# A change to a kernel

A Trainium2 kernel in raw Bass. Each change is traced through the code before it is run; then its result is given, and at the end why.

## The inputs

From the reference program:

~~~python
kernel_name = 'mk_adj_preln_d1_adj_r2_2ffb13'
_drawn_inputs = setup_inputs
def setup_inputs(seed: int=0):
    np.random.seed(seed)
    _w = jnp.asarray
    def _rec_inputs():
        import jax
        import jax.numpy as jnp
        _gk = jax.random.key(seed)
        x = -0.0001538 + 1 * jax.random.normal(jax.random.fold_in(_gk, 1), (64, 128, 384), jnp.float32)
        _a = jax.random.bernoulli(jax.random.fold_in(_gk, 2), 0.125, (64, 128, 128))
        _af = _a.astype(jnp.float32)
        _af = _af * jax.random.uniform(jax.random.fold_in(_gk, 3), (64, 128, 128), jnp.float32, 0.05, 0.999992)
        adj = _af
        return (x, adj)
    x, adj = _rec_inputs()
    def _L0_gnn_setup():
        import jax, jax.numpy as jnp
        import numpy as np
        B, N, D, H = (8, 512, 384, 12)
        HD = D // H
        def _split_heads(x):
            b, n, _ = x.shape
            return x.reshape(b, n, H, HD).transpose(0, 2, 1, 3)
        key = jax.random.key(seed)
        ks = jax.random.split(key, 10)
        input_graph = jax.random.normal(ks[0], (B, N, D), dtype=jnp.float32)
        u = jax.random.uniform(ks[1], (B, N, N), dtype=jnp.float32)
        keep = jax.random.uniform(ks[2], (B, N, N)) < 0.15
        adj = jnp.where(keep, u, 0.0)
        s = 1.0 / np.sqrt(D)
        Wq = jax.random.normal(ks[3], (D, D), dtype=jnp.float32) * s
        bq = jnp.zeros((D,), dtype=jnp.float32)
        Wk = jax.random.normal(ks[4], (D, D), dtype=jnp.float32) * s
        bk = jnp.zeros((D,), dtype=jnp.float32)
        Wv = jax.random.normal(ks[5], (D, D), dtype=jnp.float32) * s
        bv = jnp.zeros((D,), dtype=jnp.float32)
        beta = jnp.asarray(0.1, dtype=jnp.float32)
        return {'input_graph': input_graph, 'adj': adj, 'Wq': Wq, 'bq': bq, 'Wk': Wk, 'bk': bk, 'Wv': Wv, 'bv': bv, 'beta': beta}
    _L0_gnn_all = _L0_gnn_setup()
    _L0_gnn_in = {k: v for k, v in _L0_gnn_all.items() if k in ('Wq', 'bq', 'Wk', 'bk', 'Wv', 'bv', 'beta')}
    del _L0_gnn_all
    return {'x': x, 'adj': adj, 'L0_gnn_Wq': _L0_gnn_in['Wq'], 'L0_gnn_bq': _L0_gnn_in['bq'], 'L0_gnn_Wk': _L0_gnn_in['Wk'], 'L0_gnn_bk': _L0_gnn_in['bk'], 'L0_gnn_Wv': _L0_gnn_in['Wv'], 'L0_gnn_bv': _L0_gnn_in['bv'], 'L0_gnn_beta': _L0_gnn_in['beta']}
def setup_inputs(seed=0):
    import zlib
    import numpy as np
    out = dict(_drawn_inputs(seed))
    spreads = {'L0_gnn_bq': (0.0, 0.8), 'L0_gnn_bk': (0.0, 0.8), 'L0_gnn_bv': (0.0, 0.1)}
    factors = {}
    for name, (base, spread) in spreads.items():
        noise = np.random.default_rng([zlib.crc32(name.encode()), seed]).standard_normal(out[name].shape)
        drawn = base * np.exp(spread * noise) if base else spread * noise
        out[name] = jnp.asarray(drawn.astype(out[name].dtype))
    for name, factor in factors.items():
        out[name] = (out[name] * factor).astype(out[name].dtype)
    return out
~~~

## The kernel

This version passes the check below. Lines that stand in the diff are not repeated here, as marked.

~~~python
from contextlib import ExitStack
import concourse.bass as bass
from concourse import mybir
F32 = mybir.dt.float32
F32R = mybir.dt.float32r
ALU = mybir.AluOpType
ACT = mybir.ActivationFunctionType
AX = mybir.AxisListType
HEADS = 12
GROUP = 4
EPS = 1e-5
# ... lines 12 to 19 stand in the diff
    P = 128
    KC = D // P
    HC = P // HD
    NG = B // GROUP
    SCALE = float(HD) ** -0.5
    assert N == P and D % P == 0 and P % HD == 0 and KC == 3 and HC == 4 and NG == 16
    FIRST_LOOP, LAST_LOOP = 2, NG - 3
    x_v = x.rearrange("(g s) t d -> t g s d", s=GROUP)
    adj_v = adj.rearrange("(g s) q k -> q g s k", s=GROUP)
    with ExitStack() as ctx:
        def sb(name, shape, dt=F32):
            return ctx.enter_context(nc.sbuf_tensor(name, shape, dt))
        def pb(name, shape):
            return ctx.enter_context(nc.psum_tensor(name, shape, F32))
        def sem(name):
            return ctx.enter_context(nc.semaphore(name))
        w_raw = sb("w_raw", [P, KC, 3 * D])
        w_hi = sb("w_hi", [P, KC, 3 * D], F32R)
        w_lo = sb("w_lo", [P, KC, 3 * D], F32R)
        ident = sb("ident", [P, P])
        bq_raw = sb("bq_raw", [P, KC])
        bq_scaled = sb("bq_scaled", [P, KC])
        bk_col = sb("bk_col", [P, KC])
        bv_rows = sb("bv_rows", [P, D])
        beta_col = sb("beta_col", [P, 1])
        minus_half = sb("minus_half", [P, 1])
        eps_col = sb("eps_col", [P, 1])
        x_ring = sb("x_ring", [P, RING * GROUP * D])
        bn6 = sb("bn6", [P, GROUP, 6])
        meanvar = sb("meanvar", [P, GROUP, 2])
        var_eps = sb("var_eps", [P, GROUP])
        rstd = sb("rstd", [P, GROUP])
        xhat = sb("xhat", [P, GROUP, D])
        h_hi = [sb(f"h_hi{i}", [P, KC, GROUP * N], F32R) for i in range(2)]
# ... lines 54 to 60 stand in the diff
        negmax = sb("negmax", [P, 2, HEADS])
        rowsum = sb("rowsum", [P, 2, HEADS])
        rinv = sb("rinv", [P, HEADS])
        probsT = sb("probsT", [P, KC, HC * N])
        outT = sb("outT", [P, D])
        y = sb("y", [P, 2, D])
# ... lines 67 to 73 stand in the diff
        consts_set = sem("consts_set")
        w_hi_ready, w_lo_ready = sem("w_hi_ready"), sem("w_lo_ready")
        bq_ready = sem("bq_ready")
        x_loaded = [sem(f"x_loaded{i}") for i in range(2)]
        adj_loaded = [sem(f"adj_loaded{i}") for i in range(2)]
        bn6_ready, stats_ready, eps_added, rstd_ready = sem("bn6_ready"), sem("stats_ready"), sem("eps_added"), sem("rstd_ready")
        xhat_ready, hT_in_psum = sem("xhat_ready"), sem("hT_in_psum")
        h_hi_stored, h_lo_stored = sem("h_hi_stored"), sem("h_lo_stored")
        qk_in_psum, qk_stored = sem("qk_in_psum"), sem("qk_stored")
        mask_ready, bias_ready = sem("mask_ready"), sem("bias_ready")
        v_in_psum, v_stored = sem("v_in_psum"), sem("v_stored")
        scores_in_psum, masked, negmax_ready = sem("scores_in_psum"), sem("masked"), sem("negmax_ready")
# ... lines 86 to 93 stand in the diff
            def __init__(self, i, off, s):
                self.i, self.off, self.s = i, off, s
# ... lines 96 to 112 stand in the diff
                return 2 * self.i + (self.off + d)
            def pairs(self, d):
                return self.i + ((self.off + d) // 2 + 1)
            def units(self, u):
                return 12 * self.i + (QK_UNITS * self.off + u)
# ... lines 118 to 129 stand in the diff
                    body(Slot(n // 2, n % 2, s))
            with eng.Fori(FIRST_LOOP // 2, (LAST_LOOP + 1) // 2) as i:
                for off in range(2):
                    for s in range(GROUP):
                        body(Slot(i, off, s))
# ... lines 135 to 141 stand in the diff
            sp.dma_start(x_ring[:, 0:GROUP * D].rearrange("p (s d) -> p s d", s=GROUP), x_v[:, 0, :, :]).then_inc(x_loaded[0], 16)
            for c, w in enumerate((wq, wk, wv)):
                sp.dma_start(w_raw[:, :, c * D:(c + 1) * D], w.rearrange("(k p) n -> p k n", p=P)).then_inc(w_loaded[c], 16)
            with nc.allow_non_contiguous_dma(reason="bias columns, once"):
                sp.dma_start(bq_raw[:, :], bq.rearrange("(m p) -> p m", p=P)).then_inc(const_loaded, 16)
# ... lines 147 to 169 stand in the diff
        @block.gpsimd
        def _(pool):
            nc.gpsimd.memset(minus_half[:, :], -0.5).then_inc(consts_set, 1)
            nc.gpsimd.memset(eps_col[:, :], EPS).then_inc(consts_set, 1)
            nc.gpsimd.memset(ident[:, :], 0.0).then_inc(ident_zeroed, 1)
            pool.wait_ge(ident_zeroed, 1)
# ... lines 176 to 195 stand in the diff
            def weights_high(c):
                act.wait_ge(w_loaded[c], 16)
# ... lines 198 to 253 stand in the diff
                    nc.scalar.mul(bq_scaled[:, :], bq_raw[:, :], SCALE).then_inc(bq_ready, 1)
                    act.wait_ge(bq_ready, 1)
            slots(act, slot)
        @block.vector
        def _(dve):
            def weights_low(c):
# ... lines 260 to 271 stand in the diff
                    dve.wait_ge(hT_in_psum, z.t - 3)
                nc.vector.tensor_scalar(xhat[:, z.s, :], x_ring[:, bass.ds(z.ring(1, z.s), D)], meanvar[:, z.s, 0:1],
                                        rstd[:, z.s:z.s + 1], ALU.subtract, ALU.mult).then_inc(xhat_ready, 1)
            def low_part(z):
                hs = slice(z.s * N, (z.s + 1) * N)
                dve.wait_ge(h_hi_stored, z.t + 1)
# ... lines 278 to 357 stand in the diff
            pe.wait_ge(ident_ready, 1)
# ... lines 359 to 488 stand in the diff
    import numpy as _np
    import concourse.bacc as _bacc
    from concourse import mybir as _mybir
    from concourse.bass_utils import run_bass_kernel_spmd as _run
    nc = _bacc.Bacc("TRN2", target_bir_lowering=False, num_devices=1)
    arrays, args = {}, []
    for name in _INS:
        a = _np.ascontiguousarray(inputs[name])
        if a.ndim == 0:
            a = a.reshape(1)
        arrays[f"in_{name}_dram"] = a
        args.append(nc.dram_tensor(f"in_{name}_dram", a.shape, _mybir.dt.from_np(a.dtype), kind="ExternalInput").ap())
    out = nc.dram_tensor("out_0_dram", inputs["x"].shape, _mybir.dt.from_np(_np.dtype("float32")), kind="ExternalOutput").ap()
    gnn_attention(nc, *args, out)
    r = _run(nc, [arrays], core_ids=[0])
    return r.results[0]["out_0_dram"]
~~~

## The check

Each version is built for the chip and then run in the instruction-level simulator with its race detector on. The run must end, and the outputs must be finite and agree with the reference within bounds. A version can fail by a data race, a semaphore race, a deadlock, NaN or inf, wrong values, a read of memory that it has not written, or a refusal by the build. The simulator fills memory that was never written with NaN and refuses most reads of bytes that still belong to an earlier tile.

## Change 1, to the kernel above

~~~diff
--- before.py
+++ after.py
@@ -12,8 +12,10 @@
 MASKED = -9.0e15
 RING = 4
 QK_UNITS = 6
-UNIT_A = [0, 2, 4, 5]
-UNIT_B = [1, 3]
+STRETCH_1 = [[(0, 0, 5)], [(1, 4, 9)], [(3, 0, 5)], [(4, 5, 9)]]
+STRETCH_2 = [[(0, 5, 9), (1, 0, 4)], [(2, 0, 9)], [(3, 5, 9), (4, 0, 5)], [(5, 0, 9)]]
+STORE_1 = [[], [1], [2], [4]]
+STORE_2 = [[0], [], [3], [5]]
 def gnn_attention(nc, x, adj, wq, bq, wk, bk, wv, bv, beta, out):
     B, N, D = x.shape
     HD = D // HEADS
@@ -54,7 +56,7 @@
         h_lo = [sb(f"h_lo{i}", [P, KC, GROUP * N], F32R) for i in range(2)]
         qk = [sb(f"qk{i}", [P, QK_UNITS, GROUP * N]) for i in range(2)]
         adj_in = [sb(f"adj_in{i}", [P, GROUP, N]) for i in range(2)]
-        mask_term = sb("mask_term", [P, GROUP, N])
+        mask_term = sb("mask_term", [P, N])
         bias = [sb(f"bias{i}", [P, GROUP, N]) for i in range(2)]
         probs = sb("probs", [P, 2, HC, KC, N])
         v = sb("v", [P, 2, D])
@@ -67,7 +69,8 @@
         S_ps = pb("S_ps", [P, HC, 512])
         PT_ps = pb("PT_ps", [P, 2, 512])
         G_ps = pb("G_ps", [P, 2, 512])
-        outT_ps = S_ps[:, 0, 0:D]
+        v_ps = S_ps[:, 1, 0:D]
+        outT_ps = PT_ps[:, 1, 0:D]
         out_ps = PT_ps[:, 1, 0:D]
         w_loaded, const_loaded = [sem(f"w_loaded{c}") for c in range(3)], sem("const_loaded")
         ident_zeroed, ident_ready = sem("ident_zeroed"), sem("ident_ready")
@@ -86,8 +89,7 @@
         probs_ready = [sem(f"probs_ready{m}") for m in range(KC)]
         pT_in_psum = [sem(f"pT_in_psum{m}") for m in range(KC)]
         pT_stored = [sem(f"pT_stored{m}") for m in range(KC)]
-        pv_done = [sem(f"pv_done{m}") for m in range(KC)]
-        outT_stored, out_in_psum = sem("outT_stored"), sem("out_in_psum")
+        pv_done, outT_stored, out_in_psum = sem("pv_done"), sem("outT_stored"), sem("out_in_psum")
         rinv_ready, normalised, y_ready = sem("rinv_ready"), sem("normalised"), sem("y_ready")
         out_written = [sem(f"out_written{i}") for i in range(2)]
         class Slot:
@@ -96,17 +98,18 @@
                 self.static = isinstance(i, int)
                 n = 2 * i + off if self.static else FIRST_LOOP
                 self.T = -1 <= n <= NG - 2
+                self.L = self.T and not (n == NG - 2 and s == GROUP - 1) and not (n == -1 and s < GROUP - 1)
                 self.P = 0 <= n <= NG - 1
                 self.A = 1 <= n <= NG
-                self.O = 0 <= 4 * (n - 1) + s - 1 < B
+                self.E = 0 <= 4 * (n - 1) + s - 1 < B
+                self.O = 0 <= 4 * (n - 1) + s - 2 < B
                 self.par = off % 2
                 self.t = self.count(1)
                 self.a = self.count(-1)
-                self.o = self.a - 1
+                self.e = self.a - 1
+                self.o = self.a - 2
                 if self.static and not self.T:
                     self.t = B
-                if self.static and n > NG:
-                    self.a = B
             def count(self, d):
                 return 8 * self.i + (4 * (self.off + d) + self.s)
             def groups(self, d):
@@ -118,12 +121,10 @@
             def ring(self, d, s=0):
                 half, low = (self.off + d) // 2, (self.off + d) % 2
                 return ((self.i + half) % (RING // 2)) * (2 * GROUP * D) + (low * GROUP + s) * D
-        def hT_bank(z):
-            if z.static and not z.A:
-                return S_ps[:, z.s, 0:D]
-            return G_ps[:, 0 if z.s < 2 else 1, 0:D]
         def started(count):
             return not isinstance(count, int) or count > 0
+        def hT_bank(z):
+            return S_ps[:, 0 if z.A else z.s, 0:D]
         def slots(eng, body):
             for n in range(-1, FIRST_LOOP):
                 for s in range(GROUP):
@@ -135,7 +136,8 @@
             for n in range(LAST_LOOP + 1, NG + 1):
                 for s in range(GROUP):
                     body(Slot(n // 2, n % 2, s))
-            body(Slot((NG + 1) // 2, (NG + 1) % 2, 0))
+            for s in range(2):
+                body(Slot((NG + 1) // 2, (NG + 1) % 2, s))
         block = ctx.enter_context(nc.Block())
         @block.sync
         def _(sp):
@@ -147,23 +149,23 @@
                 sp.dma_start(bk_col[:, :], bk.rearrange("(m p) -> p m", p=P)).then_inc(const_loaded, 16)
             sp.dma_start(bv_rows[:, :], bv.rearrange("(a n) -> a n", a=1).broadcast_to([P, D])).then_inc(const_loaded, 16)
             sp.dma_start(beta_col[:, :], beta.rearrange("(a n) -> a n", a=1).broadcast_to([P, 1])).then_inc(const_loaded, 16)
+            sp.dma_start(x_ring[:, GROUP * D:2 * GROUP * D].rearrange("p (s d) -> p s d", s=GROUP), x_v[:, 1, :, :]).then_inc(x_loaded[1], 16)
             def slot(z):
                 if z.O:
                     sp.wait_ge(y_ready, z.o + 1)
                     sp.dma_start(out[bass.ds(z.o, 1), :, :].rearrange("b t d -> t (b d)"),
-                                 y[:, (z.s - 1) % 2, :]).then_inc(out_written[(z.s - 1) % 2], 16)
+                                 y[:, z.s % 2, :]).then_inc(out_written[z.s % 2], 16)
                 if z.T and z.s == 0:
                     if started(z.groups(0)):
-                        sp.wait_ge(bias_ready, z.groups(0))
+                        sp.wait_ge(bias_ready, z.count(0))
                     sp.dma_start(adj_in[(z.par + 1) % 2][:, :, :],
                                  adj_v[:, bass.ds(z.groups(1), 1), :, :].rearrange("q g s k -> q (g s) k")).then_inc(adj_loaded[(z.par + 1) % 2], 16)
-                    if not (z.static and z.groups(2) >= NG):
-                        if started(z.t):
-                            sp.wait_ge(stats_ready, z.t)
-                        if started(z.count(-1)):
-                            sp.wait_ge(y_ready, z.count(-1))
-                        sp.dma_start(x_ring[:, bass.ds(z.ring(2), GROUP * D)].rearrange("p (s d) -> p s d", s=GROUP),
-                                     x_v[:, bass.ds(z.groups(2), 1), :, :].rearrange("t g s d -> t (g s) d")).then_inc(x_loaded[z.par], 16)
+                if z.T and z.s == 1 and not (z.static and (z.groups(2) >= NG or z.groups(2) < 2)):
+                    sp.wait_ge(stats_ready, z.count(0))
+                    if started(z.o + 1):
+                        sp.wait_ge(y_ready, z.o + 1)
+                    sp.dma_start(x_ring[:, bass.ds(z.ring(2), GROUP * D)].rearrange("p (s d) -> p s d", s=GROUP),
+                                 x_v[:, bass.ds(z.groups(2), 1), :, :].rearrange("t g s d -> t (g s) d")).then_inc(x_loaded[z.par], 16)
             slots(sp, slot)
             for q in out_written:
                 sp.wait_ge(q, 16 * B // 2)
@@ -176,20 +178,23 @@
             nc.gpsimd.affine_select(out=ident[:, :], in_=ident[:, :], compare_op=ALU.not_equal, fill=1.0, base=0,
                                     pattern=[[-1, P]], channel_multiplier=1).then_inc(ident_ready, 1)
             pool.wait_ge(consts_set, 2)
+            def deviation(q, s):
+                pool.wait_ge(stats_ready, q + 1)
+                nc.gpsimd.tensor_tensor(var_eps[:, s:s + 1], meanvar[:, s, 1:2], eps_col[:, :], ALU.add).then_inc(eps_added, 1)
+                pool.wait_ge(eps_added, q + 1)
+                if started(q - 3):
+                    pool.wait_ge(xhat_ready, q - 3)
+                nc.gpsimd.tensor_tensor(rstd[:, s:s + 1], var_eps[:, s:s + 1], minus_half[:, :], ALU.pow).then_inc(rstd_ready, 1)
             def slot(z):
-                e = z.s
-                if z.T:
-                    pool.wait_ge(stats_ready, z.t + 1)
-                    nc.gpsimd.tensor_tensor(var_eps[:, e:e + 1], meanvar[:, e, 1:2], eps_col[:, :], ALU.add).then_inc(eps_added, 1)
-                    pool.wait_ge(eps_added, z.t + 1)
-                    if started(z.t - 3):
-                        pool.wait_ge(xhat_ready, z.t - 3)
-                    nc.gpsimd.tensor_tensor(rstd[:, e:e + 1], var_eps[:, e:e + 1], minus_half[:, :], ALU.pow).then_inc(rstd_ready, 1)
-                if z.O:
-                    e = (z.s - 1) % 2
-                    xs = x_ring[:, bass.ds(z.ring(-1, z.s - 1) if z.s else z.ring(-2, GROUP - 1), D)]
+                if z.static and z.T and not z.P and z.s == 0:
+                    for s in range(GROUP):
+                        deviation(s, s)
+                if z.O:
+                    at = z.ring(-1, z.s - 2) if z.s >= 2 else z.ring(-2, GROUP - 2 + z.s)
                     pool.wait_ge(normalised, z.o + 1)
-                    nc.gpsimd.tensor_tensor(y[:, e, :], y[:, e, :], xs, ALU.add).then_inc(y_ready, 1)
+                    nc.gpsimd.tensor_tensor(y[:, z.s % 2, :], y[:, z.s % 2, :], x_ring[:, bass.ds(at, D)], ALU.add).then_inc(y_ready, 1)
+                if z.L:
+                    deviation(z.t + 1, (z.s + 1) % GROUP)
             slots(pool, slot)
         @block.scalar
         def _(act):
@@ -198,56 +203,58 @@
                 nc.scalar.copy(w_hi[:, :, c * D:(c + 1) * D], w_raw[:, :, c * D:(c + 1) * D]).then_inc(w_hi_ready, 1)
             weights_high(0)
             weights_high(1)
+            def exponentials(z, m):
+                e = (z.s - 1) % 2
+                if m == 0:
+                    act.wait_ge(negmax_ready, z.e + 1)
+                    if started(z.e - 1):
+                        act.wait_ge(rinv_ready, z.e - 1)
+                for j in range(HC):
+                    p = probs[:, e, j, m, :]
+                    last = nc.scalar.activation(p, p, ACT.Exp, bias=negmax[:, e, j * KC + m:j * KC + m + 1],
+                                                accum_out=rowsum[:, e, m * HC + j:m * HC + j + 1])
+                last.then_inc(probs_ready[m], 1)
             def store_probsT(z, m):
-                act.wait_ge(pT_in_psum[m], z.o + 1)
-                if started(z.o):
-                    act.wait_ge(pv_done[m], z.o)
+                act.wait_ge(pT_in_psum[m], z.e + 1)
+                if m == 0 and started(z.e):
+                    act.wait_ge(pv_done, z.e)
                 nc.scalar.copy(probsT[:, m, :], PT_ps[:, m % 2, :]).then_inc(pT_stored[m], 1)
             def store_qk(z, u):
-                bank = G_ps[:, 0 if u in UNIT_A else 1, :]
                 act.wait_ge(qk_in_psum, z.units(u + 1))
                 if started(z.count(-1) - z.s):
                     act.wait_ge(scores_in_psum, z.count(-1) - z.s)
                 if u < KC:
-                    nc.scalar.activation(qk[z.par][:, u, :], bank, ACT.Identity, bias=bq_scaled[:, u:u + 1],
+                    nc.scalar.activation(qk[z.par][:, u, :], G_ps[:, u % 2, :], ACT.Identity, bias=bq_scaled[:, u:u + 1],
                                          scale=SCALE).then_inc(qk_stored, 1)
                 else:
-                    nc.scalar.activation(qk[z.par][:, u, :], bank, ACT.Identity,
+                    nc.scalar.activation(qk[z.par][:, u, :], G_ps[:, u % 2, :], ACT.Identity,
                                          bias=bk_col[:, u - KC:u - KC + 1]).then_inc(qk_stored, 1)
-            def exponentials(z, m):
-                e = z.s % 2
-                if m == 0:
-                    act.wait_ge(negmax_ready, z.a + 1)
-                    if started(z.a - 1):
-                        act.wait_ge(rinv_ready, z.a - 1)
-                for j in range(HC):
-                    s = probs[:, e, j, m, :]
-                    last = nc.scalar.activation(s, s, ACT.Exp, bias=negmax[:, e, j * KC + m:j * KC + m + 1],
-                                                accum_out=rowsum[:, e, m * HC + j:m * HC + j + 1])
-                last.then_inc(probs_ready[m], 1)
             def high_part(z):
                 act.wait_ge(hT_in_psum, z.t + 1)
+                if z.A:
+                    act.wait_ge(v_in_psum, z.a + 1)
                 nc.scalar.activation(h_hi[(z.par + 1) % 2][:, :, z.s * N:(z.s + 1) * N],
                                      hT_bank(z).rearrange("p (k t) -> p k t", k=KC), ACT.Relu).then_inc(h_hi_stored, 1)
             def slot(z):
-                if z.T and not z.A and not z.P:
+                if z.T and not z.P:
                     high_part(z)
-                if z.O:
-                    for m in range(KC):
-                        store_probsT(z, m)
-                if z.A:
+                if z.E:
                     exponentials(z, 0)
-                if z.P:
-                    store_qk(z, UNIT_A[z.s])
-                if z.T and (z.s >= 2 if z.A else z.P):
+                    exponentials(z, 1)
+                    store_probsT(z, 0)
+                    exponentials(z, 2)
+                if z.P:
+                    for u in STORE_1[z.s]:
+                        store_qk(z, u)
+                if z.E:
+                    store_probsT(z, 1)
+                if z.T and z.P:
                     high_part(z)
-                if z.A:
-                    exponentials(z, 1)
-                    exponentials(z, 2)
-                if z.P and z.s < 2:
-                    store_qk(z, UNIT_B[z.s])
-                if z.T and z.A and z.s < 2:
-                    high_part(z)
+                if z.E:
+                    store_probsT(z, 2)
+                if z.P:
+                    for u in STORE_2[z.s]:
+                        store_qk(z, u)
                 if z.static and z.T and not z.P and z.s == GROUP - 1:
                     weights_high(2)
                     act.wait_ge(const_loaded, 64)
@@ -260,12 +267,11 @@
                 dve.wait_ge(w_hi_ready, c + 1)
                 ws = slice(c * D, (c + 1) * D)
                 nc.vector.tensor_tensor(w_lo[:, :, ws], w_raw[:, :, ws], w_hi[:, :, ws].bitcast(F32), ALU.subtract).then_inc(w_lo_ready, 1)
-            def statistics(z):
-                if z.s == 0:
-                    dve.wait_ge(x_loaded[(z.par + 1) % 2], 16 * z.pairs(1))
-                nc.vector.bn_stats(bn6[:, z.s, :], x_ring[:, bass.ds(z.ring(1, z.s), D)]).then_inc(bn6_ready, 1)
+            def moments(q, at, s):
+                nc.vector.bn_stats(bn6[:, s, :], x_ring[:, bass.ds(at, D)]).then_inc(bn6_ready, 1)
+            def statistics(q, s):
                 dve.wait_ge(bn6_ready, 1).then_inc(bn6_ready, -1)
-                nc.vector.bn_aggr(meanvar[:, z.s, :], bn6[:, z.s, :]).then_inc(stats_ready, 1)
+                nc.vector.bn_aggr(meanvar[:, s, :], bn6[:, s, :]).then_inc(stats_ready, 1)
             def normalise(z):
                 dve.wait_ge(rstd_ready, z.t + 1)
                 if started(z.t - 3):
@@ -278,80 +284,86 @@
                 nc.vector.scalar_tensor_tensor(out=h_lo[(z.par + 1) % 2][:, :, hs], in0=hT_bank(z).rearrange("p (k t) -> p k t", k=KC),
                                                scalar=0.0, in1=h_hi[(z.par + 1) % 2][:, :, hs].bitcast(F32),
                                                op0=ALU.max, op1=ALU.subtract).then_inc(h_lo_stored, 1)
-            def values(z):
-                dve.wait_ge(v_in_psum, z.a + 1)
-                if started(z.a - 1):
-                    dve.wait_ge(pv_done[2], z.a - 1)
-                nc.vector.tensor_tensor(v[:, z.s % 2, :], G_ps[:, 1, 0:D], bv_rows[:, :], ALU.add).then_inc(v_stored, 1)
+            def mask_terms(z):
+                if z.s == 0:
+                    dve.wait_ge(adj_loaded[z.par], 16 * z.pairs(0))
+                if started(z.count(0)):
+                    dve.wait_ge(bias_ready, z.count(0))
+                nc.vector.tensor_scalar(mask_term[:, :], adj_in[z.par][:, z.s, :], 0.0, MASKED, ALU.is_le, ALU.mult).then_inc(mask_ready, 1)
+            def mask_bias(z):
+                if z.static and z.groups(0) == 0 and z.s == 0:
+                    dve.wait_ge(const_loaded, 64)
+                dve.wait_ge(mask_ready, z.count(0) + 1)
+                nc.vector.scalar_tensor_tensor(out=bias[z.par][:, z.s, :], in0=adj_in[z.par][:, z.s, :], scalar=beta_col[:, 0:1],
+                                               in1=mask_term[:, :], op0=ALU.mult, op1=ALU.add).then_inc(bias_ready, 1)
             def slot(z):
-                e, eo = z.s % 2, (z.s - 1) % 2
-                ahead = z.static and z.T and not z.A
-                first = ahead and not z.P
-                if ahead and z.s == 0:
-                    group = [Slot(z.i, z.off, s) for s in range(GROUP)]
-                    for w in group:
-                        statistics(w)
-                    for w in group:
-                        normalise(w)
-                    if first:
+                if z.static and z.T and not z.P:
+                    if z.s == 0:
+                        dve.wait_ge(x_loaded[0], 16)
+                        group = [Slot(z.i, z.off, s) for s in range(GROUP)]
+                        for w in group:
+                            moments(w.t, w.ring(1, w.s), w.s)
+                            statistics(w.t, w.s)
+                        for w in group:
+                            normalise(w)
                         weights_low(0)
-                if z.A:
-                    dve.wait_ge(scores_in_psum, z.a + 1)
-                    if z.s == 0:
-                        dve.wait_ge(bias_ready, z.groups(0))
-                    if started(z.a - 1):
-                        dve.wait_ge(pT_in_psum[2], z.a - 1)
-                    nc.vector.tensor_tensor(probs[:, e, :, :, :], S_ps[:, :, 0:KC * N].rearrange("p j (m k) -> p j m k", m=KC),
-                                            bias[(z.par + 1) % 2][:, z.s, :].unsqueeze(1).unsqueeze(1).broadcast_to([P, HC, KC, N]),
-                                            ALU.add).then_inc(masked, 1)
-                    dve.wait_ge(masked, z.a + 1)
-                    nc.vector.tensor_reduce(negmax[:, e, :], probs[:, e, :, :, :].rearrange("p j m k -> p (j m) k"), axis=AX.X,
-                                            op=ALU.max, negate=True).then_inc(negmax_ready, 1)
-                if z.A and (z.P or not z.O):
-                    values(z)
-                if z.T and z.A:
-                    statistics(z)
-                if z.T and z.A and not z.O:
+                elif z.T:
+                    if z.O:
+                        dve.wait_ge(pv_done, z.o + 1)
+                        if started(z.o):
+                            dve.wait_ge(out_in_psum, z.o)
+                        nc.vector.tensor_copy(outT[:, :], outT_ps).then_inc(outT_stored, 1)
                     normalise(z)
-                if z.O:
-                    dve.wait_ge(pv_done[2], z.o + 1)
-                    if started(z.o):
-                        dve.wait_ge(out_in_psum, z.o)
+                elif z.O:
+                    dve.wait_ge(pv_done, z.o + 1)
+                    dve.wait_ge(out_in_psum, z.o)
                     nc.vector.tensor_copy(outT[:, :], outT_ps).then_inc(outT_stored, 1)
-                    if z.A and not z.P:
-                        values(z)
+                if z.O:
                     dve.wait_ge(probs_ready[2], z.o + 1)
                     if started(z.o):
                         dve.wait_ge(normalised, z.o)
-                    nc.vector.reciprocal(rinv[:, :], rowsum[:, eo, :]).then_inc(rinv_ready, 1)
-                    if z.T:
-                        normalise(z)
+                    nc.vector.reciprocal(rinv[:, :], rowsum[:, z.s % 2, :]).then_inc(rinv_ready, 1)
+                if z.A:
+                    a = z.s % 2
+                    dve.wait_ge(scores_in_psum, z.a + 1)
+                    dve.wait_ge(bias_ready, z.a + 1)
+                    if started(z.a - 1):
+                        dve.wait_ge(pT_in_psum[2], z.a - 1)
+                    nc.vector.tensor_tensor(probs[:, a, :, :, :], S_ps[:, :, 0:KC * N].rearrange("p j (m k) -> p j m k", m=KC),
+                                            bias[(z.par + 1) % 2][:, z.s, :].unsqueeze(1).unsqueeze(1).broadcast_to([P, HC, KC, N]),
+                                            ALU.add).then_inc(masked, 1)
+                if z.O:
                     dve.wait_ge(rinv_ready, z.o + 1)
                     dve.wait_ge(out_in_psum, z.o + 1)
-                    if z.s == 0:
-                        done = 4 * z.i + (2 * (z.off - 1) - 1)
-                    else:
-                        done = 4 * z.i + (2 * (z.off - 1) + (z.s - 1) // 2)
+                    done = 4 * z.i + (2 * (z.off - 1) + (z.s - 2) // 2)
                     if started(done):
-                        dve.wait_ge(out_written[eo], 16 * done)
-                    nc.vector.tensor_tensor(y[:, eo, :].rearrange("p (h d) -> p h d", d=HD), out_ps.rearrange("p (h d) -> p h d", d=HD),
+                        dve.wait_ge(out_written[z.s % 2], 16 * done)
+                    nc.vector.tensor_tensor(y[:, z.s % 2, :].rearrange("p (h d) -> p h d", d=HD), out_ps.rearrange("p (h d) -> p h d", d=HD),
                                             rinv[:, :].unsqueeze(2).broadcast_to([P, HEADS, HD]), ALU.mult).then_inc(normalised, 1)
+                if z.A:
+                    dve.wait_ge(masked, z.a + 1)
+                    nc.vector.tensor_reduce(negmax[:, a, :], probs[:, a, :, :, :].rearrange("p j m k -> p (j m) k"), axis=AX.X,
+                                            op=ALU.max, negate=True).then_inc(negmax_ready, 1)
+                    dve.wait_ge(v_in_psum, z.a + 1)
+                    if started(z.a - 1):
+                        dve.wait_ge(pv_done, z.a - 1)
+                    nc.vector.tensor_tensor(v[:, a, :], v_ps, bv_rows[:, :], ALU.add).then_inc(v_stored, 1)
+                if z.L:
+                    nxt = z.ring(1, z.s + 1) if z.s < GROUP - 1 else z.ring(2)
+                    if z.s == GROUP - 1:
+                        dve.wait_ge(x_loaded[z.par], 16 * z.pairs(2))
+                    moments(z.t + 1, nxt, (z.s + 1) % GROUP)
+                if z.P:
+                    mask_terms(z)
+                if z.L:
+                    statistics(z.t + 1, (z.s + 1) % GROUP)
+                if z.P:
+                    mask_bias(z)
                 if z.T:
                     low_part(z)
-                if first and z.s == GROUP - 1:
+                if z.static and z.T and not z.P and z.s == GROUP - 1:
                     weights_low(1)
                     weights_low(2)
-                    dve.wait_ge(const_loaded, 64)
-                if z.P and z.s == GROUP - 1:
-                    dve.wait_ge(adj_loaded[z.par], 16 * z.pairs(0))
-                    if started(z.groups(0)):
-                        dve.wait_ge(bias_ready, z.groups(0))
-                    nc.vector.tensor_scalar(mask_term[:, :, :], adj_in[z.par][:, :, :], 0.0, MASKED, ALU.is_le, ALU.mult).then_inc(mask_ready, 1)
-                    dve.wait_ge(mask_ready, z.groups(1))
-                    if started(z.count(-1) - z.s):
-                        dve.wait_ge(masked, z.count(-1) - z.s)
-                    nc.vector.scalar_tensor_tensor(out=bias[z.par][:, :, :], in0=adj_in[z.par][:, :, :], scalar=beta_col[:, 0:1],
-                                                   in1=mask_term[:, :, :], op0=ALU.mult, op1=ALU.add).then_inc(bias_ready, 1)
             slots(dve, slot)
         @block.tensor
         def _(pe):
@@ -359,130 +371,104 @@
             def terms(par, k, cols, rows):
                 hi, lo = h_hi[par], h_lo[par]
                 return ((w_hi[:, k, cols], hi[:, k, rows]), (w_lo[:, k, cols], hi[:, k, rows]), (w_hi[:, k, cols], lo[:, k, rows]))
-            def qk_matmuls(z, u, part):
+            def project(z, u, first, last):
                 pairs = [t for k in range(KC) for t in terms(z.par, k, slice(u * P, (u + 1) * P), slice(0, GROUP * N))]
-                bank = 0 if u in UNIT_A else 1
-                if part[0] == 0:
+                if first == 0:
+                    if u == 0:
+                        pe.wait_ge(h_lo_stored, z.count(1) - z.s)
                     if z.static and z.units(u) in (0, KC):
                         pe.wait_ge(w_lo_ready, 1 + u // KC)
-                    if bank == 1:
-                        if z.A:
-                            pe.wait_ge(v_stored, z.a + 1)
-                        elif started(z.units(u - 1)):
-                            pe.wait_ge(qk_stored, z.units(u - 1))
-                    else:
-                        if z.s == 0 or (z.T and z.A):
-                            pe.wait_ge(h_lo_stored, z.t)
-                        before = z.units(u - (u - 1 in UNIT_B))
-                        if started(before):
-                            pe.wait_ge(qk_stored, before)
-                for n in part:
-                    last = nc.tensor.matmul(G_ps[:, bank, :], pairs[n][0], pairs[n][1], start=(n == 0), stop=(n == len(pairs) - 1))
-                if part[-1] == len(pairs) - 1:
-                    last.then_inc(qk_in_psum, 1)
+                    if started(z.units(u - 1)):
+                        pe.wait_ge(qk_stored, z.units(u - 1))
+                for n in range(first, last):
+                    mm = nc.tensor.matmul(G_ps[:, u % 2, :], pairs[n][0], pairs[n][1], start=(n == 0), stop=(n == len(pairs) - 1))
+                if last == len(pairs):
+                    mm.then_inc(qk_in_psum, 1)
+            def scores(z):
+                if started(z.a):
+                    pe.wait_ge(masked, z.a)
+                    pe.wait_ge(v_stored, z.a)
+                pe.wait_ge(h_lo_stored, z.t)
+                if z.s == 0:
+                    pe.wait_ge(qk_stored, z.units(-1))
+                ts = slice(z.s * N, (z.s + 1) * N)
+                qk_a = qk[(z.par + 1) % 2]
+                for m in range(KC):
+                    if z.s == 0 and m == KC - 1:
+                        pe.wait_ge(qk_stored, z.units(0))
+                    for j in range(HC):
+                        rs = slice(j * HD, (j + 1) * HD)
+                        last = nc.tensor.matmul(S_ps[:, j, m * N:(m + 1) * N], qk_a[rs, m, ts], qk_a[rs, KC + m, ts],
+                                                start=True, stop=True, tile_position=(j * HD, 0))
+                last.then_inc(scores_in_psum, 1)
+            def probs_times_v(z):
+                pe.wait_ge(v_stored, z.o + 1)
+                pe.wait_ge(pT_stored[2], z.o + 1)
+                for m in range(KC):
+                    for j in range(HC):
+                        h = m * HC + j
+                        last = nc.tensor.matmul(outT_ps[j * HD:(j + 1) * HD, m * N:(m + 1) * N], v[:, z.s % 2, h * HD:(h + 1) * HD],
+                                                probsT[:, m, j * N:(j + 1) * N], start=True, stop=True, tile_position=(0, j * HD))
+                last.then_inc(pv_done, 1)
             def transpose_probs(z, m):
-                pe.wait_ge(probs_ready[m], z.o + 1)
-                if m == 2:
-                    pe.wait_ge(pT_stored[0], z.o + 1)
-                elif m == 1 and started(z.o):
-                    pe.wait_ge(normalised, z.o)
-                elif started(z.o):
-                    pe.wait_ge(pT_stored[2], z.o)
+                pe.wait_ge(probs_ready[m], z.e + 1)
+                if m == 0 and started(z.e):
+                    pe.wait_ge(pT_stored[2], z.e)
+                elif m == 1 and started(z.e):
+                    pe.wait_ge(normalised, z.e)
+                elif m == 2:
+                    pe.wait_ge(pT_stored[0], z.e + 1)
                 for j in range(HC):
                     last = nc.tensor.transpose(PT_ps[:, m % 2, j * N:(j + 1) * N], probs[:, (z.s - 1) % 2, j, m, :], ident[:, :])
                 last.then_inc(pT_in_psum[m], 1)
-            def probs_times_v(z, m):
-                pe.wait_ge(pT_stored[m], z.o + 1)
-                for j in range(HC):
-                    h = m * HC + j
-                    last = nc.tensor.matmul(outT_ps[j * HD:(j + 1) * HD, m * N:(m + 1) * N], v[:, (z.s - 1) % 2, h * HD:(h + 1) * HD],
-                                            probsT[:, m, j * N:(j + 1) * N], start=True, stop=True, tile_position=(0, j * HD))
-                last.then_inc(pv_done[m], 1)
+            def transpose_out(z):
+                pe.wait_ge(outT_stored, z.o + 1)
+                for m in range(KC):
+                    last = nc.tensor.transpose(out_ps[:, m * N:(m + 1) * N], outT[:, m * N:(m + 1) * N], ident[:, :])
+                last.then_inc(out_in_psum, 1)
+            def values(z):
+                pe.wait_ge(masked, z.a + 1)
+                if z.static and z.a == 0:
+                    pe.wait_ge(w_lo_ready, 3)
+                pairs = [(hh, ww) for k in range(KC)
+                         for ww, hh in terms((z.par + 1) % 2, k, slice(2 * D, 3 * D), slice(z.s * N, (z.s + 1) * N))]
+                for n, (hh, ww) in enumerate(pairs):
+                    last = nc.tensor.matmul(v_ps, hh, ww, start=(n == 0), stop=(n == len(pairs) - 1))
+                last.then_inc(v_in_psum, 1)
             def transpose_xhat(z):
                 pe.wait_ge(xhat_ready, z.t + 1)
-                bank_used = z.t - GROUP + 1 if z.static and not z.A else z.t
-                if started(bank_used):
-                    pe.wait_ge(h_lo_stored, bank_used)
-                if not z.A:
-                    pass
-                elif z.P and z.s < 2:
-                    pe.wait_ge(qk_stored, z.units(UNIT_A[z.s] + 1))
-                elif z.s >= 2:
-                    pe.wait_ge(v_stored, z.a + 1)
+                if z.A:
+                    pe.wait_ge(masked, z.a + 1)
+                elif started(z.t - 3):
+                    pe.wait_ge(h_lo_stored, z.t - 3)
                 for k in range(KC):
                     last = nc.tensor.transpose(hT_bank(z)[:, k * N:(k + 1) * N], xhat[:, z.s, k * P:(k + 1) * P], ident[:, :])
                 last.then_inc(hT_in_psum, 1)
-            def values(z, part):
-                if part[0] == 0:
-                    if z.T or z.s == 0:
-                        pe.wait_ge(h_lo_stored, z.t)
-                    if z.s == 0 or z.P:
-                        pe.wait_ge(qk_stored, z.units(UNIT_A[z.s]) if z.P else QK_UNITS * NG)
-                    if z.static and z.a == 0:
-                        pe.wait_ge(w_lo_ready, 3)
-                    if started(z.a):
-                        pe.wait_ge(v_stored, z.a)
-                pairs = [(hh, ww) for k in range(KC)
-                         for ww, hh in terms((z.par + 1) % 2, k, slice(2 * D, 3 * D), slice(z.s * N, (z.s + 1) * N))]
-                for n in part:
-                    last = nc.tensor.matmul(G_ps[:, 1, 0:D], pairs[n][0], pairs[n][1], start=(n == 0), stop=(n == len(pairs) - 1))
-                if part[-1] == len(pairs) - 1:
-                    last.then_inc(v_in_psum, 1)
             def slot(z):
-                if z.T and not z.A and not z.P:
+                if z.T and not z.P:
                     transpose_xhat(z)
-                if z.A:
-                    if z.s == 0:
-                        pe.wait_ge(qk_stored, z.units(-1))
-                    if z.static and z.a == 0:
-                        pe.wait_ge(h_lo_stored, z.t)
-                    if started(z.a):
-                        pe.wait_ge(masked, z.a)
-                    if started(z.a - 1):
-                        pe.wait_ge(outT_stored, z.a - 1)
-                    ts = slice(z.s * N, (z.s + 1) * N)
-                    qk_a = qk[(z.par + 1) % 2]
-                    for m in range(KC):
-                        if z.s == 0 and m == KC - 1:
-                            pe.wait_ge(qk_stored, z.units(0))
-                        for j in range(HC):
-                            rs = slice(j * HD, (j + 1) * HD)
-                            last = nc.tensor.matmul(S_ps[:, j, m * N:(m + 1) * N], qk_a[rs, m, ts], qk_a[rs, KC + m, ts],
-                                                    start=True, stop=True, tile_position=(j * HD, 0))
-                    last.then_inc(scores_in_psum, 1)
-                if z.O:
+                if z.O:
+                    probs_times_v(z)
+                if z.A:
+                    scores(z)
+                if z.E:
                     transpose_probs(z, 0)
-                split = 9 if z.P or not z.O else 6
-                if z.A:
-                    values(z, range(0, split))
-                if z.O:
+                if z.O:
+                    transpose_out(z)
+                if z.P:
+                    for part in STRETCH_1[z.s]:
+                        project(z, *part)
+                if z.A:
+                    values(z)
+                if z.E:
                     transpose_probs(z, 1)
-                    if z.A:
-                        pe.wait_ge(masked, z.a + 1)
-                    pe.wait_ge(v_stored, z.o + 1)
-                    probs_times_v(z, 0)
+                if z.T and z.P:
+                    transpose_xhat(z)
+                if z.E:
                     transpose_probs(z, 2)
-                    probs_times_v(z, 1)
-                if z.P:
-                    qk_matmuls(z, UNIT_A[z.s], range(0, 4))
-                if z.O:
-                    probs_times_v(z, 2)
-                if z.P:
-                    qk_matmuls(z, UNIT_A[z.s], range(4, 9))
-                if z.T and z.P and not z.A:
-                    transpose_xhat(z)
-                if z.A and split < 9:
-                    values(z, range(split, 9))
-                if z.O:
-                    pe.wait_ge(outT_stored, z.o + 1)
-                    pe.wait_ge(pT_stored[1], z.o + 1)
-                    for m in range(KC):
-                        last = nc.tensor.transpose(out_ps[:, m * N:(m + 1) * N], outT[:, m * N:(m + 1) * N], ident[:, :])
-                    last.then_inc(out_in_psum, 1)
-                if z.P and z.s < 2:
-                    qk_matmuls(z, UNIT_B[z.s], range(0, 9))
-                if z.T and z.A:
-                    transpose_xhat(z)
+                if z.P:
+                    for part in STRETCH_2[z.s]:
+                        project(z, *part)
             slots(pe, slot)
 _INS = ['x', 'adj', 'L0_gnn_Wq', 'L0_gnn_bq', 'L0_gnn_Wk', 'L0_gnn_bk', 'L0_gnn_Wv', 'L0_gnn_bv', 'L0_gnn_beta']
 def kernel(**inputs):
~~~

### Trace

1. Hunks in order.
 - Constants: `STRETCH_1/2` list (unit, first, last) matmul ranges, `STORE_1/2` list ACT stores.
 - Buffers: `mask_term` shrinks to [P, N]. `v_ps` is S_ps bank 1; `outT_ps` moves from S_ps bank 0 to PT_ps bank 1, which `out_ps` and the m=1 transposes already use.
 - Semaphores: `pv_done` becomes one semaphore.
 - `Slot`: new `L`, `E`, `e`; `o` is now `a - 2`. `hT_bank` uses S_ps only. Two tail slots.
 - SP: group 1 of x is loaded up front; adj waits on a per-sample `bias_ready`; x loads move to s == 1.
 - Pool: `deviation` runs one sample ahead. ACT: exponentials, stores and `high_part` are reordered.
 - DVE: moments run one sample ahead, mask and bias are per sample, the order is new. PE: new order, with `project` over G_ps banks `u % 2`.

2. Slot numbers. For group step n, t = 4(n+1)+s, a = 4(n-1)+s, e = a-1, o = a-2. At n=-1, i=-1 and off=1, so t = 0..3. At n=1, s=1 gives e=0 and s=2 gives o=0. At n=17, s=0 gives e=63, o=62; s=1 gives e=64 (E false), o=63. Exactly 64 samples pass through each stage. The loop n=2..13 has E, O, A, P, T and L all true, and the flags computed from n=2 agree.

3. G_ps. PE completes the units in order 0 to 5: s0 ends 0, s1 ends 1 and 2, s2 ends 3, s3 ends 4 and 5. ACT stores s0:0, s1:1, s2:2,3, s3:4,5. `project` with first == 0 waits `qk_stored >= units(u - 1)`, so units up to u-2 are out, and u-2 is the last user of bank `u % 2`. Unit 0 waits for five units of the previous group (unit 4, bank 0); unit 1 waits for all six (unit 5, bank 1). Does a matmul in between break unit 1, left open after four matmuls? The matmuls between go to S_ps and PT_ps. By the Trainium skill's PSUM page, `first_mm` clears only its own bank, so the partial sum survives.

4. The qk buffers. `scores` at s == 0 waits `units(-1)`, which covers units 0..4; m=0 needs 0 and 3, m=1 needs 1 and 4. m=2 waits `units(0)` for unit 5. Stores wait `scores_in_psum >= 4(n-1)`, the last reader of that parity. Closed.

5. S_ps. At n=-1 and n=0 hT uses bank s. t=4 waits `h_lo_stored >= 1`, and `low_part` itself follows `h_hi_stored`, so both readers are done. At n=1, s=0, `scores` waits `h_lo_stored >= 8`: all four banks are free. Each later slot: scores fill banks 0..3, DVE adds the bias and increments `masked`, `values` waits `masked >= a+1` and writes bank 1, `transpose_xhat` waits the same and writes bank 0. The next scores wait `masked >= a`, `v_stored >= a` and `h_lo_stored >= t`. For non-T slots t is 64, and 16 T groups of four give 64 increments. The four row tiles of `scores` write four different banks.

6. PT_ps bank 1 now has three tenants. Can they overlap? `probs_times_v(o)` waits `pT_stored[2] >= o+1`; ACT reads m=1 before m=2, and the Trainium skill's TensorE page states ACT is strict FIFO. DVE copies outT after `pv_done >= o+1`. `transpose_out` waits `outT_stored >= o+1`. `transpose_probs(z, 1)` waits `normalised >= e`, and e = o+1, so DVE has read `out_ps`. For e=0 the bank is fresh, for e=1 the wait is 1. The last slot only has o=63, behind `pT_stored[2] >= 64`. Bank 0: m=2 waits `pT_stored[0] >= e+1`, m=0 waits `pT_stored[2] >= e`. The column tiles of outT sit in different quadrants.

7. The h buffers. Slot n writes h[(par+1)%2] for group n+1 while `values` reads group n-1 from that same buffer. Does the write overtake the read? `high_part` has the new `act.wait_ge(v_in_psum, z.a + 1)`, which covers columns s, and PE had finished group n-1's projections earlier in its order. DVE passes the same wait before `low_part`. Without A (n=-1, 0) each buffer is written for the first time.

8. probs, v, rowsum, negmax, probsT.
 - v[s%2] is rewritten after `pv_done >= a-1` = o+1, the read of the same parity.
 - probs[a] waits `pT_in_psum[2] >= a-1`.
 - negmax[a] was last read by the exponentials of a-2; DVE has waited `probs_ready[2] >= o+1`.
 - rowsum of e has parity (s-1)%2. ACT waits `rinv_ready >= e-1`, the reciprocal of e-2. DVE reads s%2 for o, which is that sample's parity.
 - probsT m=0 waits `pv_done >= e`, and m=1, 2 follow on ACT.

9. Statistics. At n=-1, s=0 DVE makes samples 0..3 and Pool runs `deviation(0..3)`. L is first true at n=-1, s=3: sample 4, `x_loaded[1] >= 16` (pairs(2) = -1+1+1 = 1), address ring(2) = GROUP*D, where the up-front DMA put group 1. At n=0, s=0 `normalise` needs `rstd_ready >= 5`, which Pool gives from that. meanvar slot q%4 is rewritten after DVE waited for the rstd of q-4, hence after Pool's read. rstd waits `xhat_ready >= q-3`. The last L is n=14, s=2, giving q=63. bn6 keeps its wait-and-decrement pair, with only `mask_terms` between.

10. x ring. At n, s=1 SP loads group n+2 over group n-2 after `y_ready >= o+1` = 4(n-1), every residual of that group. n=0 and n=1 fill fresh quarters 2 and 3. One completion semaphore per parity could mix two DMAs in flight; `stats_ready >= 4n+1` shows group n's DMA was already waited for, so they do not overlap. DVE needs group n+2 only at s=3 of slot n. The residual address is group n-1, sample s-2, or group n-2, sample s+2, which is o.

11. adj and bias. Group n+1's DMA waits `bias_ready >= 4n`, the last reader of that buffer. `mask_terms` waits for the previous bias before rewriting the single `mask_term`, and `mask_bias` waits for its own mask. `probs` waits `bias_ready >= a+1`. beta is covered by `const_loaded >= 64`, four DMAs.

12. Output. y has parity s%2. `done` = 2(n-1)+(s-2)//2: at n=1, s=2 it is 0; at n=2, s=0 (o=2) it is 1; at n=17, s=1 (o=63) it is 31. It equals o//2. Each parity gets 32 writes, matching the closing 16*B//2.

13. Is there a waiting cycle in a middle slot? PE starts with `pT_stored[2]` from ACT's previous slot and scores need DVE's previous slot. ACT's exp needs the previous negmax. DVE: outT after pv_done, normalise, masked, then y needs `transpose_out`, which sits behind `probs_ready[0]`, independent of this DVE slot. Then `values` needs masked; transpose m=1 needs normalised, already issued; hT, `high_part` and `low_part` follow. ACT's `STORE_1` needs only units whose last part is in stretch 1 or earlier (1, 2, 4), and `STORE_2` units 0, 3, 5 end in stretch 2. Pool's y needs normalised, and its deviation needs statistics that do not wait on it. In the warm-up, w_lo(1) and w_lo(2) follow ACT's `weights_high` at n=-1, s=3, before unit 3. No cycle.

14. Weighing. No fault was found; operands keep legal engines and memories and the arithmetic is the same. The riskiest new access is the triple use of PT_ps bank 1, closed by `pe.wait_ge(normalised, z.e)` together with `pe.wait_ge(pT_stored[2], z.o + 1)` and `pe.wait_ge(outT_stored, z.o + 1)`. Next is `high_part` over h still read by `values`, closed by the `v_in_psum` wait. The forecast is a pass; the residual risk lies in a same-engine order that the detector might want guarded.

Verdict before the run: it passes the check (chance of passing: 90 in 100).

### Result

The version passed the check. It also gave the right result on a Trainium2 chip.

## Why change 1 passed

A near version failed with a semaphore race:

~~~text
SemaphoreRace: SP (I-63) increments semaphore 110:x_loaded0 from 16 to 32 and is not ordered after DVE (I-1247)'s wait for it >= 16, which can be met by SP (I-52) (incremented it to 16) and also by this update: on hardware the wait may pass after either.
~~~

From that version to this one:

~~~diff
--- before.py
+++ after.py
@@ -162,4 +162,5 @@
                                  adj_v[:, bass.ds(z.groups(1), 1), :, :].rearrange("q g s k -> q (g s) k")).then_inc(adj_loaded[(z.par + 1) % 2], 16)
                 if z.T and z.s == 1 and not (z.static and (z.groups(2) >= NG or z.groups(2) < 2)):
+                    sp.wait_ge(stats_ready, z.count(0))
                     if started(z.o + 1):
                         sp.wait_ge(y_ready, z.o + 1)
~~~

The place that could most easily break is the first x load that a slot issues, into a fresh quarter of the ring. At n=0, s=1 SP issues group 2's DMA, which raises `x_loaded[0]` from 16 to 32, while DVE's `dve.wait_ge(x_loaded[0], 16)` is meant for group 0's DMA. In the near version nothing holds SP there. `z.o + 1` is -4, so `started` is false and the `y_ready` wait is skipped, and the adj DMA's wait at s=0 is skipped because `z.groups(0)` is 0. The message names this: SP (I-63) takes x_loaded0 from 16 to 32, unordered after DVE (I-1247)'s wait.

`sp.wait_ge(stats_ready, z.count(0))` is `stats_ready >= 1` at that slot. DVE increments it after passing the x wait, so the second DMA cannot feed that wait.

Elsewhere other waits already order the reload. At n=1 the s=0 wait `bias_ready >= 4` comes after DVE's `x_loaded[1]` wait. From n=2 on, `y_ready >= 4(n-1)` does the work.

The rule comes from the message. The Trainium skill's DMA page gives the chip reason: two DMAs in flight on one semaphore can fill each other's count. The near version on a chip: not run. The other reuses hold as steps 3 to 8 trace them.

The trace in hindsight. Step 10 decided it: it named two DMAs mixing on one parity semaphore and closed that with `stats_ready >= 4n+1`. It did not say that the wait is indispensable only at n=0, where both the `y_ready` wait and the adj DMA's `bias_ready` wait are skipped; at n=1 `y_ready` is skipped too, but `bias_ready >= 4` stands.

Step 13 is false in "w_lo(1) and w_lo(2) follow ACT's `weights_high` at n=-1, s=3". `weights_high(0)` and `weights_high(1)` run before the slots; only `weights_high(2)` stands at s=3. The no-cycle finding is unaffected.

Step 14 ranked PT_ps bank 1 and the h buffers as riskiest and left out the x semaphore. Its open doubt, same-engine order under the detector, is settled for the simulator by the pass. The correct chip run is separate evidence about results there. No step rested on left-out lines.

To carry over. When a DMA load is moved earlier or preloaded while its completion semaphore is shared by alternate groups, check in the first trips, where `started` guards drop waits, that the next DMA on that semaphore is still ordered after the consumer's wait for the previous one, or after the increments that this wait counts.
